# A change to a kernel

A Trainium2 kernel in raw Bass. Each change is traced through the code before it is run; then its result is given, and at the end why.

## The inputs

From the reference program:

~~~python
kernel_name = 'mk_xattn_ffn_d2_seqx_r8_d75ab4'
~~~

The reference program's inputs, by name, type and shape:

~~~text
x: float32 [4, 512, 128]
ctx_1024: float32 [4, 77, 128]
L0_xattn_Wq: float32 [128, 1024]
L0_xattn_Wk: float32 [128, 1024]
L0_xattn_Wv: float32 [128, 1024]
L0_xattn_Wo: float32 [1024, 128]
L0_ffn_Wq: float32 [512, 128]
L0_ffn_keys: float32 [4, 128, 2, 64]
L0_ffn_down_embed: float32 [2048, 128]
L0_ffn_up_embed: float32 [2048, 128]
L0_ffn_Wg: float32 [512, 128]
L0_ffn_Wu: float32 [512, 128]
L0_ffn_Wd: float32 [128, 512]
L1_xattn_fm_w: float32 [8, 8]
L1_xattn_fm_b: float32 [8]
L1_xattn_fc_w: float32 [128, 256]
L1_xattn_fc_b: float32 [128]
L1_ffn_gate_w: float32 [64, 128]
L1_ffn_gate_bias: float32 [64]
L1_ffn_We_gate: float32 [64, 128, 64]
L1_ffn_We_up: float32 [64, 128, 64]
L1_ffn_We_down: float32 [64, 64, 128]
L1_ffn_Ws_gate: float32 [128, 64]
L1_ffn_Ws_up: float32 [128, 64]
L1_ffn_Ws_down: float32 [64, 128]
~~~

## The kernel

This version passes the check below. Parts that the changes do not touch are left out, as marked.

~~~python
import concourse.bass as bass
from concourse import mybir
from contextlib import ExitStack
import numpy as np
F32 = mybir.dt.float32
F32R = mybir.dt.float32r
ALU = mybir.AluOpType
ACT = mybir.ActivationFunctionType
AX = mybir.AxisListType.X
P = 128
BATCH, SEQ, D = 4, 512, 128
TOKENS = BATCH * SEQ
TILES = TOKENS // P
PER_BATCH = SEQ // P
KEYS = 77
CTX = BATCH * KEYS
HEADS = 16
ALL_KEYS = HEADS * KEYS
KEY_CHUNKS = (ALL_KEYS + P - 1) // P
# ... lines 20 to 22 left out
SIM_HEADS, SUBKEYS, TOPK = 4, 128, 8
# ... lines 24 to 27 left out
MOE_E, MOE_F = 64, 64
PAIRS = MOE_E // 2
GROUPS, GROUP_E, TOP_GROUPS = 8, 8, 4
TW_SCALE = 2.5
BIG = 1e30
class Memory:
    def __init__(self, nc, stack, name):
        self.nc, self.stack, self.name = nc, stack, name
    def sb(self, name, shape, dt=F32):
        return self.stack.enter_context(self.nc.sbuf_tensor(f"{self.name}_{name}", list(shape), dt))
    def bank(self, name):
        return self.stack.enter_context(self.nc.psum_tensor(f"{self.name}_{name}", [P, 512], F32))
    def sem(self, name):
        return self.stack.enter_context(self.nc.semaphore(f"{self.name}_{name}"))
class Chain:
    def __init__(self, eng, sem, base=0):
        self.eng, self.sem, self.base, self.n = eng, sem, base, 0
    def link(self, instruction):
        self.n += 1
        instruction.then_inc(self.sem, 1)
        self.eng.wait_ge(self.sem, self.base + self.n)
class Norm:
    def __init__(self, nc, m, x, xnT, ident, eps):
        self.nc, self.x, self.xnT, self.ident, self.eps = nc, x, xnT, ident, eps
        self.xn = m.sb("xn", [P, TILES, D])
        self.stats = m.sb("stats", [P, TILES, 6])
        self.moments = m.sb("moments", [P, TILES, 2])
        self.sd, self.rstd = m.sb("sd", [P, TILES]), m.sb("rstd", [P, TILES])
        self.banks = [m.bank(f"xn_turned{i}") for i in range(2)]
        self.stats_ready, self.moments_ready, self.sd_ready, self.rstd_ready, self.xn_ready, self.turned, self.kept = (
            m.sem(n) for n in ("stats_ready", "moments_ready", "sd_ready", "rstd_ready", "xn_ready", "xn_turned", "xn_kept"))
    def vector(self, dve):
# ... lines 60 to 66 stand in the diff
        last.then_inc(self.stats_ready, 1)
        dve.wait_ge(self.stats_ready, 1)
# ... lines 69 to 74 stand in the diff
    def vector_scale(self, t):
        scaled = self.nc.vector.tensor_scalar(self.xn[:, t, :], self.x[:, t, :], self.moments[:, t, 0:1], self.rstd[:, t:t + 1], ALU.subtract, ALU.mult)
        if t % 4 == 3:
            scaled.then_inc(self.xn_ready, 1)
    def scalar_deviation(self, act):
        act.wait_ge(self.moments_ready, 1)
        self.nc.scalar.activation(self.sd[:, :], self.moments[:, :, 1], ACT.Sqrt, bias=self.eps[:, 0:1]).then_inc(self.sd_ready, 1)
    def tensor(self, pe):
        for g in range(4):
            pe.wait_ge(self.xn_ready, g + 1)
            if g >= 2:
                pe.wait_ge(self.kept, g - 1)
            for i in range(4):
                last = self.nc.tensor.transpose(self.banks[g % 2][:, P * i:P * i + P], self.xn[:, 4 * g + i, :], self.ident[:, :])
            last.then_inc(self.turned, 1)
    def scalar_keep(self, act):
        for g in range(4):
            act.wait_ge(self.turned, g + 1)
            self.nc.scalar.activation(self.xnT[:, 512 * g:512 * g + 512], self.banks[g % 2][:, :], ACT.Copy).then_inc(self.kept, 1)
def layer_norm(nc, name, x, xnT, ident, eps):
    with ExitStack() as stack:
        norm = Norm(nc, Memory(nc, stack, name), x, xnT, ident, eps)
        block = stack.enter_context(nc.Block())
        @block.vector
        def _(dve):
            norm.vector(dve)
        @block.scalar
        def _(act):
            norm.scalar_deviation(act)
            norm.scalar_keep(act)
        @block.tensor
        def _(pe):
            norm.tensor(pe)
def attention(nc, m, stack, x, source, ident, keyT, value, scale, pieces):
# ... lines 109 to 111 left out
    turn_bank, out_bank = m.bank("turn"), m.bank("out")
    neg_top = m.sb("neg_top", [P, 2, HEADS])
    EXPS = 4
    exps = m.sb("exps", [P, EXPS, PADDED_KEYS])
    sums = m.sb("sums", [P, EXPS, HEADS])
    inverse = m.sb("inverse", [P, 2, HEADS])
    probsT = m.sb("probsT", [P, 2, KEY_CHUNKS, P])
    queries_ready = m.sem("queries_ready")
    CREDIT = 2
    AHEAD = 2
    scores_ready, neg_top_ready, exps_ready, inverse_ready, probs_ready = (
        m.sem(n) for n in ("scores_ready", "neg_top_ready", "exps_ready", "inverse_ready", "probs_ready"))
    ROUNDS = [range(4 * r, min(4 * r + 4, KEY_CHUNKS)) for r in range(3)]
    R = len(ROUNDS)
    turned, kept, out_ready, out_added, padded = (m.sem(n) for n in ("turned", "kept", "out_ready", "out_added", "padded"))
    block = stack.enter_context(nc.Block())
# ... lines 128 to 137 left out
    def _(pool):
        nc.gpsimd.memset(exps[:, :, ALL_KEYS:PADDED_KEYS], 0.0).then_inc(padded, 1)
    @block.tensor
    def _(pe):
        pe.sem_inc(turned, R * EXPS)
# ... lines 143 to 153 left out
        def turn(b, k, r):
# ... lines 155 to 184 left out
    def _(act):
# ... lines 186 to 190 left out
        def exponentials(b, k, more):
# ... lines 192 to 194 left out
            for bank, (first, heads) in enumerate(BANK_HEADS):
                for i in range(heads):
                    h = first + i
                    last = nc.scalar.activation(exps[:, k % EXPS, KEYS * h:KEYS * h + KEYS],
                                                scores_bank[k % 2][bank][:, KEYS * i:KEYS * i + KEYS], ACT.Exp,
                                                bias=neg_top[:, k % 2, h:h + 1], accum_out=sums[:, k % EXPS, h:h + 1])
# ... lines 201 to 209 left out
    def _(dve):
# ... lines 211 to 227 left out
        def keep(b, k, r):
# ... lines 229 to 235 left out
        def add(b, k):
# ... lines 237 to 253 left out
class Early:
    SHAPES = dict(
        features=dict(fm=[P, 8], fb=[P, 1], fcT=[P, 2, D], by16=[P, 8], by8=[P, 16], sign=[P, 1], fcb=[P, D]),
        ffn=dict(wgT=[P, INTER], wuT=[P, INTER], wdT=[P, INTER // P, D], downT=[P, EXPERTS], up=[P, E_CHUNKS, D]),
        gating=dict(gate_w=[P, MOE_E], bias=[P, MOE_E], half_id=[P, MOE_E]))
# ... lines 259 to 267 left out
    def wait(self, eng, stage):
        eng.wait_ge(self.loaded[stage], self.needed[stage])
def dense_setup(nc, mk, io, x, xnT, ident, eps, ctxT, keyT, value, early):
    with ExitStack() as stack:
        m = Memory(nc, stack, "a0s")
        norm = Norm(nc, m, x, xnT, ident, eps)
# ... lines 274 to 281 left out
        proj, kv_kept, folded, keys_kept, values_kept, turned, turned_kept = (
            m.sem(n) for n in ("proj", "kv_kept", "folded", "keys_kept", "values_kept", "turned", "turned_kept"))
        TURNS = BATCH * KEY_CHUNKS // 4
        block = stack.enter_context(nc.Block())
        @block.sync
        def _(sp):
            sp.dma_start(wk[:, :], io["Wk"]).then_inc(k_loaded, 16)
            for w, name in ((wqT, "WqT"), (wo, "Wo")):
                for half in range(2):
                    rows = slice(64 * half, 64 * half + 64)
                    sp.dma_start(w[rows, half:HEADS:2, :], io[name][rows]).then_inc(fold_loaded, 16)
            sp.dma_start(x[:, :, :], io["x"]).then_inc(x_loaded, 16)
            sp.dma_start(ident[:, :], io["ident"]).then_inc(ident_loaded, 16)
            early.load(sp)
        @block.gpsimd
        def _(pool):
            nc.gpsimd.memset(eps[:, :], EPS).then_inc(eps_ready, 1)
            nc.gpsimd.memset(valueT[:, :, ALL_KEYS:PADDED_KEYS], 0.0).then_inc(padded, 1)
        @block.tensor
        def _(pe):
# ... lines 302 to 333 left out
        def _(act):
            act.dma_start(ctxT[:, :], io["ctxT"]).then_inc(k_loaded, 16)
            act.dma_start(wv[:, :], io["Wv"]).then_inc(v_loaded, 16)
            for n in range(16):
                act.wait_ge(proj, n + 1)
                nc.scalar.activation((kT, vT)[n % 2][:, n // 2, :], banks[n % NB][:, 0:CTX], ACT.Copy).then_inc(kv_kept, 1)
            act.wait_ge(eps_ready, 1)
            norm.scalar_deviation(act)
            keys = keyT[:, :].rearrange("p (b h k) -> p b h k", b=BATCH, h=HEADS)
            for n in range(0, 2 * HEADS, 2):
                act.wait_ge(folded, n + 1)
                nc.scalar.activation(keys[:, :, n // 2, :], banks[n % NB][:, 0:CTX].rearrange("p (b k) -> p b k", b=BATCH), ACT.Copy).then_inc(keys_kept, 1)
            norm.scalar_keep(act)
            keep_turned(nc, act, value, banks, turned, turned_kept, TURNS)
        @block.vector
        def _(dve):
            for w in (wqT, wo):
                nc.vector.memset(w[0:64, 1:HEADS:2, :], 0.0)
                last = nc.vector.memset(w[64:P, 0:HEADS:2, :], 0.0)
            last.then_inc(zeroed, 1)
            dve.wait_ge(x_loaded, 16)
            norm.vector_moments(dve)
            values = valueT[:, :, 0:ALL_KEYS].rearrange("p b (h k) -> p b h k", h=HEADS)
            for n in range(1, 2 * HEADS, 2):
                dve.wait_ge(folded, n + 1)
                nc.vector.tensor_copy(values[:, :, n // 2, :], banks[n % NB][:, 0:CTX].rearrange("p (b k) -> p b k", b=BATCH)).then_inc(values_kept, 1)
                norm.vector_scale(n // 2)
def keep_turned(nc, act, value, banks, turned, turned_kept, turns):
    for t in range(turns):
        act.wait_ge(turned, t + 1)
        nc.scalar.activation(value[:, 4 * D * t:4 * D * t + 4 * D], banks[t % len(banks)][:, :], ACT.Copy).then_inc(turned_kept, 1)
def dense_attention(nc, io, x, xnT, ident, eps, ctxT, early):
    with ExitStack() as keep:
        mk = Memory(nc, keep, "a0")
        keyT = mk.sb("keyT", [P, BATCH * ALL_KEYS])
# ... lines 369 to 374 left out
FEATURE_CHUNKS = 2
def feature_setup(nc, io, x, xnT, ident, eps, ctxT, keyT, value, spread, signed_bias, early, sim_w):
    CH = FEATURE_CHUNKS
    with ExitStack() as stack:
        m = Memory(nc, stack, "a1s")
        norm = Norm(nc, m, x, xnT, ident, eps)
        NB = 6
        fm, fb, fcT, by16, by8, sign = (early.tensors["features"][n] for n in ("fm", "fb", "fcT", "by16", "by8", "sign"))
        wq, keysT = m.sb("wq", [P, SIM_HEADS, D]), m.sb("keysT", [P, SIM_HEADS, SUBKEYS])
        minus_fm = m.sb("minus_fm", [P, 8])
        features = m.sb("features", [P, CH, CTX])
        valueT = m.sb("valueT", [P, BATCH, PADDED_KEYS])
        banks = [m.bank(f"b{i}") for i in range(NB)]
        loaded, sims_folded, sims_kept, minus_ready, spread_ready, z_ready, features_ready, keys_ready, folded, folded_kept, turned, turned_kept, padded = (
            m.sem(n) for n in ("loaded", "sims_folded", "sims_kept", "minus_ready", "spread_ready", "z_ready", "features_ready", "keys_ready", "folded",
                               "folded_kept", "turned", "turned_kept", "padded"))
        TURNS = BATCH * KEY_CHUNKS // 4
        half = 4 * KEYS
        block = stack.enter_context(nc.Block())
        @block.sync
        def _(sp):
            sp.dma_start(wq[:, :, :], io["ffn_wq"]).then_inc(loaded, 16)
            sp.dma_start(keysT[:, :, :], io["keysT"]).then_inc(loaded, 16)
        @block.gpsimd
        def _(pool):
            nc.gpsimd.memset(valueT[:, :, ALL_KEYS:PADDED_KEYS], 0.0).then_inc(padded, 1)
        @block.vector
        def _(dve):
            def spread_out():
                nc.vector.tensor_scalar(minus_fm[:, :], fm[:, :], -1.0, None, ALU.mult).then_inc(minus_ready, 1)
                dve.wait_ge(minus_ready, 1)
                s4 = spread[:, :].rearrange("p (h s e) -> p h s e", h=HEADS, s=2)
                for s, w in enumerate((fm, minus_fm)):
                    nc.vector.tensor_tensor(s4[:, :, s, :], w[:, :].unsqueeze(1).broadcast_to([P, HEADS, 8]),
                                            by8[:, :].unsqueeze(2).broadcast_to([P, HEADS, 8]), ALU.mult)
# ... lines 410 to 425 stand in the diff
            pe.wait_ge(spread_ready, 1)
            for ch in range(CH):
                nc.tensor.matmul(banks[ch][:, 0:CTX], spread[:, P * ch:P * ch + P], ctxT[:, :], start=True, stop=True).then_inc(z_ready, 1)
            pe.wait_ge(loaded, 32)
            for p in range(2):
                rows = slice(64 * p, 64 * p + 64)
# ... lines 432 to 438 stand in the diff
                b, i = n // 4, n % 4
                pe.wait_ge(keys_ready, b + 1)
                if n >= NB:
# ... lines 442 to 447 stand in the diff
                if t >= NB:
                    pe.wait_ge(turned_kept, t - NB + 1)
                for i in range(4):
                    b, c = (4 * t + i) // KEY_CHUNKS, (4 * t + i) % KEY_CHUNKS
                    last = nc.tensor.transpose(banks[t % NB][:, P * i:P * i + P], valueT[:, b, P * c:P * c + P], ident[:, :])
                last.then_inc(turned, 1)
        @block.scalar
        def _(act):
            for ch in range(CH):
                act.wait_ge(z_ready, ch + 1)
                nc.scalar.activation(features[:, ch, :], banks[ch][:, 0:CTX], ACT.Exp, bias=signed_bias[:, 0:1]).then_inc(features_ready, 1)
            for p in range(2):
# ... lines 460 to 469 stand in the diff
    with ExitStack() as keep:
        mk = Memory(nc, keep, "a1")
        features = mk.sb("features", [P, CH, TOKENS])
        with ExitStack() as stack:
            m = Memory(nc, stack, "a1q")
            fcb = early.tensors["features"]["fcb"]
            banks = [m.bank(f"z{i}") for i in range(8)]
            z_ready = m.sem("z_ready")
            block = stack.enter_context(nc.Block())
            @block.vector
            def _(dve):
                early.wait(dve, "features")
                nc.vector.tensor_tensor(x[:, :, :], x[:, :, :], fcb[:, :].unsqueeze(1).broadcast_to([P, TILES, D]), ALU.add)
            @block.tensor
            def _(pe):
                for n in range(8):
                    nc.tensor.matmul(banks[n][:, :], spread[:, P * (n % CH):P * (n % CH) + P], xnT[:, SEQ * (n // CH):SEQ * (n // CH) + SEQ],
                                     start=True, stop=True).then_inc(z_ready, 1)
            @block.scalar
            def _(act):
                for n in range(8):
                    act.wait_ge(z_ready, n + 1)
                    nc.scalar.activation(features[:, n % CH, SEQ * (n // CH):SEQ * (n // CH) + SEQ], banks[n][:, :], ACT.Exp, bias=signed_bias[:, 0:1])
# ... lines 493 to 496 left out
def product_key_ffn(nc, x, xnT, ident, early, sim_w):
    wgT, wuT, wdT, downT, up = (early.tensors["ffn"][n] for n in ("wgT", "wuT", "wdT", "downT", "up"))
    with ExitStack() as stack:
# ... lines 500 to 502 left out
        PAIR_T = 2 * P
        STREAMS = 3
        Y, X, TOPS = 0, SIM_HEADS * SUBKEYS, SIM_HEADS * (SUBKEYS + ROWS)
# ... lines 506 to 509 left out
        best = m.sb("best", [P, 2, SIM_HEADS, TOPK])
        shifted, ex = m.sb("shifted", [P, 2, WIDTH]), m.sb("ex", [P, 2, WIDTH])
        pairs = m.sb("pairs", [P, SIM_HEADS, TOPK * TOPK])
        picked = m.sb("picked", [P, SIM_HEADS, TOPK])
        total, inverse = m.sb("total", [P, SIM_HEADS]), m.sb("inverse", [P, SIM_HEADS])
# ... lines 515 to 523 left out
        tokens_ready, sims_ready, shifted_ready, ex_ready, selected, diag_ready = (
            m.sem(n) for n in ("tokens_ready", "sims_ready", "shifted_ready", "ex_ready", "selected", "diag_ready"))
        FEEDS, SILUS = 12, 10
        feed_ready, silu_ready, hidden_ready = (m.sem(n) for n in ("feed_ready", "silu_ready", "hidden_ready"))
        prod_ready, prod_used, kept_ready, weight_ready, mixed_ready = (
            m.sem(n) for n in ("prod_ready", "prod_used", "kept_ready", "weight_ready", "mixed_ready"))
        out_ready, out_added, best_ready, own_ready, select_chain, keep_chain = (
            m.sem(n) for n in ("out_ready", "out_added", "best_ready", "own_ready", "select_chain", "keep_chain"))
# ... lines 532 to 536 left out
        SELECT_LINKS = 4
        KEEP_LINKS = 4 + (1 in OWN)
        block = stack.enter_context(nc.Block())
        @block.tensor
        def _(pe):
# ... lines 542 to 619 left out
        def _(act):
# ... lines 621 to 631 left out
            def silus(q, i):
                pair = q * 2 + i
                for s in range(SILUS):
# ... lines 635 to 639 left out
                    bank = feed_bank[s % 3][:, :].rearrange("p (c t) -> p c t", t=PAIR_T)
# ... lines 641 to 672 left out
        def _(pool):
            def diagonals(q, k):
                n = q * T + k
                pool.wait_ge(selected, n + 1)
                if k >= 2:
                    pool.wait_ge(weight_ready, (n - 1) * 2)
                r = inverse[:, 0:SIM_HEADS]
                streams = [P, 1, P]
                nc.gpsimd.tensor_tensor(diag[:, k % 2, 0:1, :], ident[:, :].unsqueeze(1), r[:, 0:1].unsqueeze(2).broadcast_to(streams), ALU.mult)
                nc.gpsimd.tensor_tensor(diag[:, k % 2, 1:STREAMS, :], ident[:, :].unsqueeze(1).broadcast_to([P, 2, P]),
                                        r[:, 2:4].unsqueeze(2).broadcast_to([P, 2, P]), ALU.mult).then_inc(diag_ready, 1)
            diagonals(0, 0)
            diagonals(0, 1)
            diagonals(0, 2)
            diagonals(0, 3)
            with pool.Fori(1, TILES // T) as q:
                for k in range(T):
                    diagonals(q, k)
        @block.vector
        def _(dve):
            tt = nc.vector.tensor_tensor
# ... lines 694 to 716 left out
            def select(q, k):
                n = q * T + k
                chain = Chain(dve, select_chain, n * SELECT_LINKS)
# ... lines 720 to 734 left out
            def keep_picked(q, k, half):
                n = q * T + k
                chain = Chain(dve, keep_chain, n * KEEP_LINKS + half)
# ... lines 738 to 757 left out
                nc.vector.scalar_tensor_tensor(both, prod[:, half, 1, :], ratio[:, 0:1], both, op0=ALU.mult, op1=ALU.add).then_inc(prod_used, 1)
# ... lines 759 to 766 left out
                if own:
                    last.then_inc(keep_chain, 1)
                    dve.wait_ge(keep_chain, chain.base + 2)
# ... lines 770 to 772 left out
                nc.vector.scalar_tensor_tensor(unclipped_w[:, :, :], unclipped[:, :, :], -1.0, inverse[:, :].unsqueeze(1).broadcast_to([P, 2, SIM_HEADS]),
                                               op0=ALU.mult, op1=ALU.mult, accum_out=minus_sum[:, :]).then_inc(keep_chain, 1)
                dve.wait_ge(keep_chain, chain.base + (2 + extra))
                nc.vector.tensor_scalar(clip_add[:, :], minus_sum[:, :], float(SIM_HEADS), total[:, 0:1], ALU.add, ALU.mult).then_inc(keep_chain, 1)
                dve.wait_ge(keep_chain, chain.base + (3 + extra))
                tt(both[:, HALF - 1:HALF], both[:, HALF - 1:HALF], clip_add[:, :], ALU.add).then_inc(kept_ready, 1)
# ... lines 779 to 788 left out
            def join(q, i):
                pair = q * 2 + i
                for s in range(2):
                    dve.wait_ge(feed_ready, pair * FEEDS + (SILUS + s + 1))
                    gates = hidden[:, i % 2, 2 * s:2 * s + 2, :]
                    tt(gates, gates,
                       feed_bank[(SILUS + s) % 3][:, :].rearrange("p (c t) -> p c t", t=PAIR_T), ALU.mult).then_inc(hidden_ready, 1)
            def add(q, k):
# ... lines 797 to 799 left out
                tt(row, row, out_bank[:, 0:D], ALU.add).then_inc(out_added, 1)
# ... lines 801 to 821 left out
            with dve.Fori(0, TILES // T - 1) as q:
                for k in range(1, T + 1):
                    step(q, k)
            for k in range(1, T):
                step(TILES // T - 1, k, ahead=k < T - 2)
            mix(TILES // T - 1, T - 1, 1)
            add(TILES // T - 1, T - 1)
def expert_ffn(nc, io, x, xnT, ident, out, early):
    with ExitStack() as keep:
# ... lines 831 to 909 stand in the diff
            NG = TOKENS // 512
            STEP = 2 * NG
            LOOPS = PAIRS // 2
            LAG = 2
            RING = 4
            tok_hi, tok_lo = m.sb("tok_hi", [P, TOKENS], F32R), m.sb("tok_lo", [P, TOKENS], F32R)
            raw = m.sb("raw", [P, 2, W])
            one, one_ready = m.sb("one", [P, 1]), m.sem("one_ready")
# ... lines 918 to 922 left out
            g_bank, u_bank, c_bank = m.bank("g"), m.bank("u"), m.bank("c")
            y_bank = [m.bank(f"y{i}") for i in range(NG)]
            t_bank = m.bank("t")
            raw_loaded = [m.sem(f"raw{i}_loaded") for i in range(2)]
            tok_hi_ready, tok_lo_ready, w_hi_ready, w_ready = (m.sem(n) for n in ("tok_hi_ready", "tok_lo_ready", "w_hi_ready", "w_ready"))
            g_ready, u_ready, c_ready, silu_ready, gu_ready, hid_ready, hi_ready, lo_ready, hid_used = (
                m.sem(n) for n in ("g_ready", "u_ready", "c_ready", "silu_ready", "gu_ready", "hid_ready", "hi_ready", "lo_ready", "hid_used"))
            y_ready, y_kept, turned, x_ready, stored = (m.sem(n) for n in ("y_ready", "y_kept", "turned", "x_ready", "stored"))
# ... lines 931 to 937 left out
            def _(sp):
                def load(pair, slot, src):
                    sp.dma_start(raw[:, slot, :], src).then_inc(raw_loaded[slot], 16)
                load(0, 0, io["shared"])
                load(1, 1, io["pairs"][:, 0:W])
                def reload(turn, slot, pair):
                    sp.wait_ge(w_ready, turn - 1)
                    load(turn, slot, io["pairs"][:, bass.ds(pair * W, W)])
                with sp.Fori(0, LOOPS - 1) as i:
                    for slot in range(2):
                        reload(i * 2 + (2 + slot), slot, i * 2 + (1 + slot))
                reload(PAIRS, 0, PAIRS - 1)
                for g in range(NG):
                    sp.wait_ge(x_ready, g + 1)
                    sp.dma_start(out[:, 4 * g:4 * g + 4, :], x[:, 4 * g:4 * g + 4, :]).then_inc(stored, 16)
                sp.wait_ge(stored, 16 * NG)
            @block.gpsimd
            def _(pool):
                def split(pair, slot, loads, free):
                    pool.wait_ge(raw_loaded[slot], loads)
                    if free is not None:
                        pool.wait_ge(hid_used, free)
                    nc.gpsimd.tensor_tensor(w_hi[:, slot, :], raw[:, slot, :], one[:, :].broadcast_to([P, W]), ALU.mult).then_inc(w_hi_ready, 1)
                    pool.wait_ge(w_hi_ready, pair + 1)
                    return nc.gpsimd.tensor_tensor(w_lo[:, slot, :], raw[:, slot, :], w_hi[:, slot, :].bitcast(F32), ALU.subtract)
                nc.gpsimd.memset(one[:, :], 1.0).then_inc(one_ready, 1)
                pool.wait_ge(one_ready, 1)
                split(0, 0, 16, None).then_inc(w_ready, 1)
                with pool.Fori(0, LOOPS) as i:
                    for s in range(2):
                        slot = (1 + s) % 2
                        pair = i * 2 + (1 + s)
                        free = i * STEP + (NG if s else 1)
                        split(pair, slot, (i + 1 + s) * 16, free)
                        nc.gpsimd.tensor_copy(spread[:, slot, :, :], half_id[:, bass.ds((i * 2 + s) * 2, 2)].unsqueeze(2).broadcast_to([P, 2, MOE_F])).then_inc(w_ready, 1)
            @block.tensor
            def _(pe):
# ... lines 975 to 979 left out
                def up(base, n, pair, shared=False):
# ... lines 981 to 986 left out
                    split_product(g_bank[:, :], (slot, slice(0, P)), hi, lo, True, True).then_inc(g_ready, 1)
                    if not (shared and n == 0):
                        pe.wait_ge(gu_ready, base + n)
                    split_product(u_bank[:, :], (slot, slice(P, 2 * P)), hi, lo, True, True).then_inc(u_ready, 1)
                    if not shared:
                        pe.wait_ge(hid_ready, base + n)
                        nc.tensor.matmul(c_bank[:, :], spread[:, slot, :, :].rearrange("p a f -> p (a f)"),
                                         combT[:, 512 * g:512 * g + 512], start=True, stop=True).then_inc(c_ready, 1)
                def down(base, n, shared=False, stop=False):
                    g, slot = n % NG, (n // NG + (0 if shared else 1)) % 2
                    pe.wait_ge(lo_ready, base + (n + 1))
                    split_product(y_bank[g][:, :], (slot, slice(2 * P, 3 * P)), hid_hi[:, n % RING, :], hid_lo[:, n % RING, :],
                                  shared, stop).then_inc(hid_used, 1)
# ... lines 1000 to 1005 stand in the diff
                            up(NG, n - NG, 1)
                        if n >= LAG:
                            down(0, n - LAG, shared=True)
                def step(base, pair):
                    for n in range(STEP):
                        k = n + LAG
                        up(base, k, pair + k // NG)
                        down(base, n)
                def last_step(base, pair):
                    for n in range(STEP):
                        k = n + LAG
# ... lines 1017 to 1022 stand in the diff
                        last = nc.tensor.matmul(y_bank[g][:, P * i:P * i + P], x[:, 4 * g + i, :], ident[:, :], start=False, stop=(i == 3))
                    last.then_inc(y_ready, 1)
                for g in range(NG):
                    pe.wait_ge(y_kept, g + 1)
                    if g:
                        pe.wait_ge(x_ready, g)
                    for i in range(4):
                        t = 4 * g + i
                        last = nc.tensor.transpose(t_bank[:, P * i:P * i + P], yT[:, P * t:P * t + P], ident[:, :])
                    last.then_inc(turned, 1)
            @block.scalar
            def _(act):
                def silu(base, n, first=False):
                    act.wait_ge(g_ready, base + (n + 1))
                    if not first:
                        act.wait_ge(gu_ready, base + (n - 1))
                    nc.scalar.activation(gate[:, n % 2, :], g_bank[:, :], ACT.Silu).then_inc(silu_ready, 1)
                def high(base, n, first=False):
                    act.wait_ge(hid_ready, base + (n + 1))
# ... lines 1042 to 1051 stand in the diff
                            high(0, n - 1, first=True)
                def step(base, pair):
                    for n in range(STEP):
                        silu(base, n)
                        high(base, n - 1)
# ... lines 1057 to 1062 stand in the diff
                    nc.scalar.activation(yT[:, 512 * g:512 * g + 512], y_bank[g][:, :], ACT.Copy).then_inc(y_kept, 1)
            @block.vector
            def _(dve):
                def hidden(base, n, shared=False):
                    dve.wait_ge(silu_ready, base + (n + 1))
                    dve.wait_ge(u_ready, base + (n + 1))
                    nc.vector.tensor_tensor(gu[:, n % 2, :], gate[:, n % 2, :], u_bank[:, :], ALU.mult).then_inc(gu_ready, 1)
                    dve.wait_ge(gu_ready, base + (n + 1))
                    if shared:
                        nc.vector.tensor_copy(hid[:, n % 2, :], gu[:, n % 2, :]).then_inc(hid_ready, 1)
                    else:
                        dve.wait_ge(c_ready, base + (n + 1 - NG))
                        nc.vector.tensor_tensor(hid[:, n % 2, :], gu[:, n % 2, :], c_bank[:, :], ALU.mult).then_inc(hid_ready, 1)
# ... lines 1076 to 1084 stand in the diff
                            low(0, n - 1)
                def step(base, pair):
                    for n in range(STEP):
                        hidden(base, n)
                        low(base, n - 1)
# ... lines 1090 to 1095 stand in the diff
                    nc.vector.tensor_copy(x[:, 4 * g:4 * g + 4, :], t_bank[:, :].rearrange("p (t d) -> p t d", t=4)).then_inc(x_ready, 1)
def program(nc, io, out, stop=9):
    with ExitStack() as stack:
        m = Memory(nc, stack, "main")
        x = m.sb("x", [P, TILES, D])
        xnT = m.sb("xnT", [P, TOKENS])
        ctxT = m.sb("ctxT", [P, CTX])
        ident = m.sb("ident", [P, P])
        eps = m.sb("eps", [P, 1])
        early = Early(Memory(nc, stack, "early"), io)
        sim_w = m.sb("sim_w", [P, 2, SIM_HEADS * SUBKEYS])
        dense_attention(nc, io, x, xnT, ident, eps, ctxT, early)
        with ExitStack() as layer1:
            m1 = Memory(nc, layer1, "layer1")
            keyT, value = m1.sb("keyT", [P, BATCH * ALL_KEYS]), m1.sb("value", [P, BATCH * KEY_CHUNKS * D])
            spread, signed_bias = m1.sb("spread", [P, FEATURE_CHUNKS * P]), m1.sb("signed_bias", [P, 1])
            if stop > 1:
                feature_setup(nc, io, x, xnT, ident, eps, ctxT, keyT, value, spread, signed_bias, early, sim_w)
# ... lines 1114 to 1120 left out
        else:
            with ExitStack() as s:
                stored = Memory(nc, s, "st").sem("stored")
                block = s.enter_context(nc.Block())
                @block.sync
                def _(sp):
                    sp.dma_start(out, x[:, :, :]).then_inc(stored, 16)
                    sp.wait_ge(stored, 16)
def kernel(**inputs):
# ... lines 1130 to 1142 left out
    laid = {
# ... lines 1144 to 1161 left out
        "bias": np.tile(a["L1_ffn_gate_bias"], (P, 1)),
# ... lines 1163 to 1172 left out
    io = {k: nc.dram_tensor(f"in_{k}", v.shape, F32, kind="ExternalInput").ap() for k, v in laid.items()}
# ... lines 1174 to 1178 left out
~~~

## The check

Each version is built for the chip and then run in the instruction-level simulator with its race detector on. The run must end, and the outputs must be finite and agree with the reference within bounds. A version can fail by a data race, a semaphore race, a deadlock, NaN or inf, wrong values, a read of memory that it has not written, or a refusal by the build. The simulator fills memory that was never written with NaN and refuses most reads of bytes that still belong to an earlier tile.

## Change 1, to the kernel above

~~~diff
--- before.py
+++ after.py
@@ -60,7 +60,7 @@
         self.vector_moments(dve)
         for t in range(TILES):
             self.vector_scale(t)
-    def vector_moments(self, dve):
+    def vector_moments(self, dve, meanwhile=None):
         nc = self.nc
         for t in range(TILES):
             last = nc.vector.bn_stats(self.stats[:, t, :], self.x[:, t, :])
@@ -69,6 +69,8 @@
         for t in range(TILES):
             last = nc.vector.bn_aggr(self.moments[:, t, :], self.stats[:, t, :])
         last.then_inc(self.moments_ready, 1)
+        if meanwhile:
+            meanwhile()
         dve.wait_ge(self.sd_ready, 1)
         nc.vector.reciprocal(self.rstd[:, :], self.sd[:, :]).then_inc(self.rstd_ready, 1)
         dve.wait_ge(self.rstd_ready, 1)
@@ -410,16 +412,19 @@
                 nc.vector.tensor_tensor(signed_bias[:, :], fb[:, :], sign[:, :], ALU.mult).then_inc(spread_ready, 1)
             early.wait(dve, "features")
             spread_out()
-            norm.vector(dve)
-            dve.wait_ge(features_ready, CH)
-            k4 = keyT[:, :].rearrange("p (b h k) -> p b h k", b=BATCH, h=HEADS)
-            f4 = features[:, :, :].rearrange("p c (b k) -> p c b k", b=BATCH)
-            for b in range(BATCH):
-                for ch in range(CH):
-                    last = nc.vector.tensor_tensor(k4[:, b, 8 * ch:8 * ch + 8, :],
-                                                   f4[:, ch, b, :].unsqueeze(1).broadcast_to([P, 8, KEYS]),
-                                                   by16[:, :].unsqueeze(2).broadcast_to([P, 8, KEYS]), ALU.mult)
-                last.then_inc(keys_ready, 1)
+            def spread_keys():
+                dve.wait_ge(features_ready, CH)
+                k4 = keyT[:, :].rearrange("p (b h k) -> p b h k", b=BATCH, h=HEADS)
+                f4 = features[:, :, :].rearrange("p c (b k) -> p c b k", b=BATCH)
+                for b in range(BATCH):
+                    for ch in range(CH):
+                        last = nc.vector.tensor_tensor(k4[:, b, 8 * ch:8 * ch + 8, :],
+                                                       f4[:, ch, b, :].unsqueeze(1).broadcast_to([P, 8, KEYS]),
+                                                       by16[:, :].unsqueeze(2).broadcast_to([P, 8, KEYS]), ALU.mult)
+                    last.then_inc(keys_ready, 1)
+            norm.vector_moments(dve, spread_keys)
+            for t in range(TILES):
+                norm.vector_scale(t)
         @block.tensor
         def _(pe):
             early.wait(pe, "features")
@@ -432,7 +437,6 @@
                 for h in range(SIM_HEADS):
                     last = nc.tensor.matmul(banks[2 + p][:, SUBKEYS * h:SUBKEYS * h + SUBKEYS], wq[rows, h, :], keysT[rows, h, :], start=True, stop=True)
                 last.then_inc(sims_folded, 1)
-            norm.tensor(pe)
             pe.wait_ge(sims_kept, 2)
             pe.wait_ge(features_ready, CH)
             for n in range(4 * BATCH):
@@ -442,6 +446,7 @@
                     pe.wait_ge(folded_kept, n - NB + 1)
                 nc.tensor.matmul(banks[n % NB][:, 0:half], fcT[:, i // 2, :], keyT[:, b * ALL_KEYS + half * i:b * ALL_KEYS + half * i + half],
                                  start=True, stop=True).then_inc(folded, 1)
+            norm.tensor(pe)
             pe.wait_ge(folded_kept, 4 * BATCH)
             pe.wait_ge(padded, 1)
             for t in range(TURNS):
@@ -460,10 +465,10 @@
                 act.wait_ge(sims_folded, p + 1)
                 nc.scalar.activation(sim_w[:, p, :], banks[2 + p][:, :], ACT.Copy).then_inc(sims_kept, 1)
             norm.scalar_deviation(act)
-            norm.scalar_keep(act)
             for n in range(4 * BATCH):
                 act.wait_ge(folded, n + 1)
                 nc.scalar.activation(valueT[:, n // 4, half * (n % 4):half * (n % 4) + half], banks[n % NB][:, 0:half], ACT.Copy).then_inc(folded_kept, 1)
+            norm.scalar_keep(act)
             keep_turned(nc, act, value, banks, turned, turned_kept, TURNS)
 def feature_attention(nc, x, xnT, ident, keyT, value, spread, signed_bias, early):
     CH = FEATURE_CHUNKS
@@ -831,79 +836,73 @@
         mk = Memory(nc, keep, "f1")
         combT = mk.sb("combT", [P, TOKENS], F32R)
         gate_w, bias, half_id = (early.tensors["gating"][n] for n in ("gate_w", "bias", "half_id"))
-        with ExitStack() as stack:
-            m = Memory(nc, stack, "f1g")
-            wide = [P, TILES, MOE_E]
-            score, biased, masked, sel = (m.sb(n, wide) for n in ("score", "biased", "masked", "sel"))
-            hi_lo = m.sb("hi_lo", [P, TILES, 2, MOE_E], F32R)
-            tour = [m.sb(f"tour{i}", [P, TILES, GROUPS, 4]) for i in range(6)]
-            group_score, group_top, mask = (m.sb(n, [P, TILES, GROUPS]) for n in ("group_score", "group_top", "mask"))
-            picked = m.sb("picked", [P, TILES, 8])
-            total, inverse = m.sb("total", [P, TILES]), m.sb("inverse", [P, TILES])
-            logit_bank = [m.bank(f"logit{i}") for i in range(2)]
-            turn_bank = [m.bank(f"turn{i}") for i in range(4)]
-            chain, logits_ready, exp_ready, comb_ready, turned = (m.sem(n) for n in ("chain", "logits_ready", "exp_ready", "comb_ready", "turned"))
-            block = stack.enter_context(nc.Block())
-            @block.tensor
-            def _(pe):
-                early.wait(pe, "gating")
-                for t in range(TILES):
-                    i = nc.tensor.matmul(logit_bank[t // 8][:, MOE_E * (t % 8):MOE_E * (t % 8) + MOE_E], xnT[:, P * t:P * t + P], gate_w[:, :], start=True, stop=True)
-                i.then_inc(logits_ready, 1)
-                pe.wait_ge(comb_ready, 1)
-                for t in range(TILES):
-                    i = nc.tensor.transpose(turn_bank[t // 4][:, P * (t % 4):P * (t % 4) + P],
-                                            hi_lo[:, t, :, :].rearrange("p s e -> p (s e)").bitcast(F32), ident[:, :])
-                i.then_inc(turned, 1)
-            @block.scalar
-            def _(act):
-                act.wait_ge(logits_ready, 1)
-                for i in range(2):
-                    last = nc.scalar.activation(score[:, 8 * i:8 * i + 8, :], logit_bank[i][:, :].rearrange("p (t e) -> p t e", e=MOE_E), ACT.Sigmoid)
-                last.then_inc(exp_ready, 1)
-                act.wait_ge(turned, 1)
-                for i in range(4):
-                    nc.scalar.activation(combT[:, 512 * i:512 * i + 512], turn_bank[i][:, :], ACT.Copy)
-            @block.vector
-            def _(dve):
-                k = Chain(dve, chain)
-                tt, ts = nc.vector.tensor_tensor, nc.vector.tensor_scalar
-                early.wait(dve, "gating")
-                dve.wait_ge(exp_ready, 1)
-                k.link(tt(biased[:, :, :], score[:, :, :], bias[:, :].unsqueeze(1).broadcast_to(wide), ALU.add))
-                b4 = biased[:, :, :].rearrange("p t (g e) -> p t g e", e=GROUP_E)
-                flat = [t[:, :, :, :].rearrange("p t g e -> p (t g) e") for t in tour]
-                b3 = b4.rearrange("p t g e -> p (t g) e")
-                best, next_, low, keep_best, keep_next = flat[0], flat[1], flat[2], flat[3], flat[4]
-                tt(best, b3[:, :, 0:4], b3[:, :, 4:8], ALU.max)
-                k.link(tt(next_, b3[:, :, 0:4], b3[:, :, 4:8], ALU.min))
-                for n in (2, 1):
-                    a, c = slice(0, n), slice(n, 2 * n)
-                    tt(low[:, :, a], best[:, :, a], best[:, :, c], ALU.min)
-                    tt(keep_best[:, :, a], best[:, :, a], best[:, :, c], ALU.max)
-                    k.link(tt(keep_next[:, :, a], next_[:, :, a], next_[:, :, c], ALU.max))
-                    k.link(tt(next_[:, :, a], low[:, :, a], keep_next[:, :, a], ALU.max))
-                    best, keep_best = keep_best, best
-                k.link(tt(group_score[:, :, :].rearrange("p t g -> p (t g)").unsqueeze(2), best[:, :, 0:1], next_[:, :, 0:1], ALU.add))
-                for t in range(TILES):
-                    last = nc.vector.max(group_top[:, t, :], group_score[:, t, :])
-                k.link(last)
-                k.link(tt(mask[:, :, :], group_score[:, :, :], group_top[:, :, TOP_GROUPS - 1:TOP_GROUPS].broadcast_to([P, TILES, GROUPS]), ALU.is_ge))
-                k.link(ts(mask[:, :, :], mask[:, :, :], 1.0, BIG, ALU.subtract, ALU.mult))
-                k.link(tt(masked[:, :, :].rearrange("p t (g e) -> p (t g) e", e=GROUP_E), b3,
-                          mask[:, :, :].rearrange("p t g -> p (t g)").unsqueeze(2).broadcast_to([P, TILES * GROUPS, GROUP_E]), ALU.add))
-                for t in range(TILES):
-                    last = nc.vector.max(picked[:, t, :], masked[:, t, :])
-                k.link(last)
-                k.link(tt(sel[:, :, :], masked[:, :, :], picked[:, :, 7:8].broadcast_to(wide), ALU.is_ge))
-                k.link(tt(sel[:, :, :], sel[:, :, :], score[:, :, :], ALU.mult))
-                k.link(nc.vector.tensor_reduce(total[:, :], sel[:, :, :], AX, ALU.add))
-                k.link(ts(total[:, :], total[:, :], 1e-20, None, ALU.add))
-                k.link(nc.vector.reciprocal(inverse[:, :], total[:, :]))
-                k.link(ts(inverse[:, :], inverse[:, :], TW_SCALE, None, ALU.mult))
-                k.link(tt(sel[:, :, :], sel[:, :, :], inverse[:, :].unsqueeze(2).broadcast_to(wide), ALU.mult))
-                k.link(nc.vector.tensor_copy(hi_lo[:, :, 0, :], sel[:, :, :]))
-                tt(hi_lo[:, :, 1, :], sel[:, :, :], hi_lo[:, :, 0, :].bitcast(F32), ALU.subtract).then_inc(comb_ready, 1)
+        m = Memory(nc, keep, "f1g")
+        wide = [P, TILES, MOE_E]
+        score, biased, masked, sel = (m.sb(n, wide) for n in ("score", "biased", "masked", "sel"))
+        hi_lo = m.sb("hi_lo", [P, TILES, 2, MOE_E], F32R)
+        tour = [m.sb(f"tour{i}", [P, TILES, GROUPS, 4]) for i in range(6)]
+        group_score, group_top, mask = (m.sb(n, [P, TILES, GROUPS]) for n in ("group_score", "group_top", "mask"))
+        picked = m.sb("picked", [P, TILES, 8])
+        total, inverse = m.sb("total", [P, TILES]), m.sb("inverse", [P, TILES])
+        chain, logits_ready, exp_ready, comb_ready, turned, comb_kept = (m.sem(n) for n in ("chain", "logits_ready", "exp_ready", "comb_ready", "turned", "comb_kept"))
+        def gate_tensor(pe, logit_bank, turn_bank):
+            early.wait(pe, "gating")
+            for t in range(TILES):
+                i = nc.tensor.matmul(logit_bank[t // 8][:, MOE_E * (t % 8):MOE_E * (t % 8) + MOE_E], xnT[:, P * t:P * t + P], gate_w[:, :], start=True, stop=True)
+            i.then_inc(logits_ready, 1)
+            pe.wait_ge(comb_ready, 1)
+            for t in range(TILES):
+                i = nc.tensor.transpose(turn_bank[t // 4][:, P * (t % 4):P * (t % 4) + P],
+                                        hi_lo[:, t, :, :].rearrange("p s e -> p (s e)").bitcast(F32), ident[:, :])
+            i.then_inc(turned, 1)
+        def gate_scalar(act, logit_bank, turn_bank):
+            act.wait_ge(logits_ready, 1)
+            for i in range(2):
+                last = nc.scalar.activation(score[:, 8 * i:8 * i + 8, :], logit_bank[i][:, :].rearrange("p (t e) -> p t e", e=MOE_E), ACT.Sigmoid)
+            last.then_inc(exp_ready, 1)
+            act.wait_ge(turned, 1)
+            for i in range(4):
+                last = nc.scalar.activation(combT[:, 512 * i:512 * i + 512], turn_bank[i][:, :], ACT.Copy)
+            last.then_inc(comb_kept, 1)
+        def gate_vector(dve):
+            k = Chain(dve, chain)
+            tt, ts = nc.vector.tensor_tensor, nc.vector.tensor_scalar
+            early.wait(dve, "gating")
+            dve.wait_ge(exp_ready, 1)
+            k.link(tt(biased[:, :, :], score[:, :, :], bias[:, :].unsqueeze(1).broadcast_to(wide), ALU.add))
+            b4 = biased[:, :, :].rearrange("p t (g e) -> p t g e", e=GROUP_E)
+            flat = [t[:, :, :, :].rearrange("p t g e -> p (t g) e") for t in tour]
+            b3 = b4.rearrange("p t g e -> p (t g) e")
+            best, next_, low, keep_best, keep_next = flat[0], flat[1], flat[2], flat[3], flat[4]
+            tt(best, b3[:, :, 0:4], b3[:, :, 4:8], ALU.max)
+            k.link(tt(next_, b3[:, :, 0:4], b3[:, :, 4:8], ALU.min))
+            for n in (2, 1):
+                a, c = slice(0, n), slice(n, 2 * n)
+                tt(low[:, :, a], best[:, :, a], best[:, :, c], ALU.min)
+                tt(keep_best[:, :, a], best[:, :, a], best[:, :, c], ALU.max)
+                k.link(tt(keep_next[:, :, a], next_[:, :, a], next_[:, :, c], ALU.max))
+                k.link(tt(next_[:, :, a], low[:, :, a], keep_next[:, :, a], ALU.max))
+                best, keep_best = keep_best, best
+            k.link(tt(group_score[:, :, :].rearrange("p t g -> p (t g)").unsqueeze(2), best[:, :, 0:1], next_[:, :, 0:1], ALU.add))
+            for t in range(TILES):
+                last = nc.vector.max(group_top[:, t, :], group_score[:, t, :])
+            k.link(last)
+            k.link(tt(mask[:, :, :], group_score[:, :, :], group_top[:, :, TOP_GROUPS - 1:TOP_GROUPS].broadcast_to([P, TILES, GROUPS]), ALU.is_ge))
+            k.link(ts(mask[:, :, :], mask[:, :, :], 1.0, BIG, ALU.subtract, ALU.mult))
+            k.link(tt(masked[:, :, :].rearrange("p t (g e) -> p (t g) e", e=GROUP_E), b3,
+                      mask[:, :, :].rearrange("p t g -> p (t g)").unsqueeze(2).broadcast_to([P, TILES * GROUPS, GROUP_E]), ALU.add))
+            for t in range(TILES):
+                last = nc.vector.max(picked[:, t, :], masked[:, t, :])
+            k.link(last)
+            k.link(tt(sel[:, :, :], masked[:, :, :], picked[:, :, 7:8].broadcast_to(wide), ALU.is_ge))
+            k.link(tt(sel[:, :, :], sel[:, :, :], score[:, :, :], ALU.mult))
+            k.link(nc.vector.tensor_reduce(total[:, :], sel[:, :, :], AX, ALU.add))
+            k.link(ts(total[:, :], total[:, :], 1e-20, None, ALU.add))
+            k.link(nc.vector.reciprocal(inverse[:, :], total[:, :]))
+            k.link(ts(inverse[:, :], inverse[:, :], TW_SCALE, None, ALU.mult))
+            k.link(tt(sel[:, :, :], sel[:, :, :], inverse[:, :].unsqueeze(2).broadcast_to(wide), ALU.mult))
+            k.link(nc.vector.tensor_copy(hi_lo[:, :, 0, :], sel[:, :, :]))
+            tt(hi_lo[:, :, 1, :], sel[:, :, :], hi_lo[:, :, 0, :].bitcast(F32), ALU.subtract).then_inc(comb_ready, 1)
         with ExitStack() as stack:
             m = Memory(nc, stack, "f1e")
             W = 3 * P
@@ -1000,6 +999,8 @@
                 def first_step():
                     pe.wait_ge(tok_lo_ready, 1)
                     for n in range(NG + LAG):
+                        if n == LAG:
+                            pe.wait_ge(comb_kept, 1)
                         if n < NG:
                             up(0, n, 0, shared=True)
                         else:
@@ -1017,6 +1018,7 @@
                         if k < STEP:
                             up(base, k, pair + k // NG)
                         down(base, n)
+                gate_tensor(pe, [c_bank, t_bank], y_bank)
                 steps(pe, first_step, step, last_step)
                 for g in range(NG):
                     for i in range(4):
@@ -1042,10 +1044,11 @@
                     if not first:
                         act.wait_ge(hid_used, base + (n + 2 - RING))
                     nc.scalar.activation(hid_hi[:, n % RING, :], hid[:, n % 2, :], ACT.Copy).then_inc(hi_ready, 1)
-                def first_step():
+                def token_split():
                     for i in range(NG):
                         last = nc.scalar.activation(tok_hi[:, 512 * i:512 * i + 512], xnT[:, 512 * i:512 * i + 512], ACT.Copy)
                     last.then_inc(tok_hi_ready, 1)
+                def first_step():
                     for n in range(NG):
                         silu(0, n, first=(n < 2))
                         if n:
@@ -1057,6 +1060,8 @@
                 def last_step(base, pair):
                     step(base, pair)
                     high(base, STEP - 1)
+                token_split()
+                gate_scalar(act, [c_bank, t_bank], y_bank)
                 steps(act, first_step, step, last_step)
                 for g in range(NG):
                     act.wait_ge(y_ready, g + 1)
@@ -1076,9 +1081,10 @@
                 def low(base, n):
                     dve.wait_ge(hi_ready, base + (n + 1))
                     nc.vector.tensor_tensor(hid_lo[:, n % RING, :], hid[:, n % 2, :], hid_hi[:, n % RING, :].bitcast(F32), ALU.subtract).then_inc(lo_ready, 1)
-                def first_step():
+                def token_split():
                     dve.wait_ge(tok_hi_ready, 1)
                     nc.vector.tensor_tensor(tok_lo[:, :], xnT[:, :], tok_hi[:, :].bitcast(F32), ALU.subtract).then_inc(tok_lo_ready, 1)
+                def first_step():
                     for n in range(NG):
                         hidden(0, n, shared=True)
                         if n:
@@ -1090,6 +1096,8 @@
                 def last_step(base, pair):
                     step(base, pair)
                     low(base, STEP - 1)
+                token_split()
+                gate_vector(dve)
                 steps(dve, first_step, step, last_step)
                 for g in range(NG):
                     dve.wait_ge(turned, g + 1)
~~~

### Trace

1. The hunks, in the diff's order:
 - `vector_moments` gains `meanwhile`, called between the `moments_ready` increment and the `sd_ready` wait.
 - `feature_setup`, Vector: the `keyT` products become `spread_keys`, run as that callback; `vector_scale` runs afterwards.
 - `feature_setup`, Tensor: `norm.tensor(pe)` moves from before the 16 fold matmuls to after them.
 - `feature_setup`, Scalar: `norm.scalar_keep(act)` moves behind the 16 `valueT` copies.
 - `expert_ffn`: the gating block dissolves. Its tensors stay on `keep`, its banks are dropped, its code becomes `gate_tensor`, `gate_scalar` and `gate_vector`, and a semaphore `comb_kept` is added.
 - Expert block, Tensor: `gate_tensor(pe, [c_bank, t_bank], y_bank)` precedes `steps`, with a `comb_kept` wait at `n == LAG`.
 - Expert block, Scalar and Vector: `token_split`, then the gate function, then `steps`.

2. Does `feature_setup` deadlock? Vector posts `spread_ready` and `moments_ready`, then waits `features_ready` 2. Tensor makes the z products after `spread_ready`, and Scalar makes both features from them without needing Vector again. Scalar then takes `sims_folded`, and `scalar_deviation` needs only `moments_ready`, already posted. `sd_ready` follows while Vector makes keys. Folds wait `keys_ready` b+1 for b = 0..3 and, from n = 6, `folded_kept` n-5, which Scalar supplies. Then `norm.tensor` waits `xn_ready` 1..4, and `kept` 1 and 2 come from `scalar_keep`, placed after the folds on Scalar. No cycle.

3. Are banks safe in the new order? Folds n = 0, 1 write the z banks after `pe.wait_ge(features_ready, CH)`; n = 2, 3 write the sims banks after `pe.wait_ge(sims_kept, 2)`. The norm owns two further banks, 6 + 2 = 8. The late `turn` transposes still follow `folded_kept` 16. Vector's `vector_scale` reads `moments` and `rstd` behind `rstd_ready`. Closed. `dense_setup` calls `vector_moments(dve)` with the default None, so its order is unaltered.

4. Does the space hold with gating tensors kept alive? Gating: four of 4096 bytes, `hi_lo` 8192, `tour` 12288, three of 512, `picked` 512, two of 64, total 39040 bytes per partition. The expert tensors are partly in lines left out, so no exact total can be formed; the printed ones (`tok_hi`, `tok_lo`, `raw`, `combT`) are tens of KiB against about 208 KiB usable. No printed line shows an overflow. PSUM: g, u, c, four y (NG = 2048/512 = 4), t make 8 banks, and the gating banks are borrowed from them.

5. Are the borrowed banks ordered? Logits go to `c_bank` and `t_bank`; Scalar's Sigmoid reads both before `exp_ready`. Gate transposes fill `y_bank[0..3]`, and Scalar copies them to `combT` before `comb_kept`. At n = 0, 1 Tensor touches only the g and u banks in `up(..., shared=True)`. At n = 2 it waits `comb_kept` 1 before `down(0, 0, shared=True)` writes `y_bank[0]`. `c_bank` and `combT` are first used at n = NG = 4, after that wait. The first y products pass `shared` as the start flag, so stale transposed values are overwritten. Closed by `pe.wait_ge(comb_kept, 1)`.

6. Does Pool still see `half_id` loaded, the block barrier being gone? Its `tensor_copy` follows `split(1, ...)` with free = 0*STEP + 1, so it waits `hid_used` 1, posted by Tensor's `down`, which follows `early.wait(pe, "gating")` in `gate_tensor`. Closed.

7. Can the gating phase hang? Scalar posts `tok_hi_ready`, then waits `logits_ready` from Tensor. Vector makes `tok_lo`, then waits `exp_ready`, runs the chain and posts `comb_ready`. Tensor transposes, and Scalar copies. No wait turns back.

8. Which semaphores do the gate functions use? They are nested functions, and they read `turned`, `chain`, `comb_ready` and others from `expert_ffn` when called. The gating part binds `chain, logits_ready, exp_ready, comb_ready, turned, comb_kept`. Later in the same function, ahead of the engine programs, stands the unchanged line `y_ready, y_kept, turned, x_ready, stored = (m.sem(n) ...)`. A `with` body opens no Python scope, so `turned` is rebound to `f1e_turned`. The calls come afterwards, inside the engine bodies. Formerly the gating block consumed its own `turned` before the rebinding.

9. What values result? Tensor's `i.then_inc(turned, 1)` in `gate_tensor` raises `f1e_turned` to 1. Scalar's `act.wait_ge(turned, 1)` waits on the same object, so gating itself still works. At the end Tensor's four groups raise it to 2, 3, 4, 5. Vector's tail is `dve.wait_ge(turned, g + 1)`, that is 1, 2, 3, 4. Each wait is therefore one increment too early.

10. Does another wait protect the tail? At g = 0 Vector passes at once with the value 1 left from gating. It has finished its last `low`, which orders it only behind `hi_ready`. It runs `tensor_copy(x[:, 0:4, :], t_bank[...])` and posts `x_ready` 1. Meanwhile Tensor must still do its last `down`s, which wait `lo_ready`, then the residual matmuls that read `x[:, 4 * g + i, :]`, then wait `y_kept` 1 and write `t_bank` by transposes for g = 0. Nothing orders Vector's write of `x[:, 0:4, :]` with Tensor's reads of those bytes, nor its read of `t_bank` with the g = 0 transposes. The `if g: pe.wait_ge(x_ready, g)` guard skips g = 0.

11. And for g = 1? Vector waits 2, posted by the transposes of g = 0, and copies group 0's result into `x[:, 4:8, :]`. Tensor enters g = 1 on `x_ready` 1, already posted by the premature copy, and writes `t_bank` while Vector reads it. The last, g = 3, gets group 2's data. The Trainium skill says the engines run in parallel and synchronise only through semaphores, and that two engines on one PSUM bank and quadrant collide.

12. Is it instead a semaphore race? All increments of `turned` come from Tensor in program order, and the first is always the gate's. The gate's increment to 1 is ordered before Vector's later waits through `comb_kept` and the shared steps. No wait can be met by either of two increments; it is simply met one stage early. What is unordered is the memory.

13. Weighing: setup order, borrowed banks and the gating handshake hold. The fault is the rebound `turned`, present on every schedule. It would also leave wrong values in `out`, but the unordered accesses to `x` and `t_bank` are met first, by the race detector. Forecast: a data race at the output tail of `expert_ffn`.

Verdict before the run: it fails with a data race (chance of passing: 4 in 100).

### Result

The version failed with a data race.

~~~text
RaceCondition: Single-core race (core 0)
READ(main_x) without proper synchronization with prior op WRITE(main_x) which is DVE instruction #1659, but this READ is only synchronized with DVE instructions through #1658.
Prior Instruction I-6393 : DVE TensorCopy wait:S[f1e_turned]>=1 out=[dt.float32@main_x_set:[[2048, 128], [1, 512]]] in=[dt.float32@f1e_t_set:[[512, 128], [1, 512]]]  update:S[f1e_x_ready]++1
Current Instruction I-5912 :  PE Matmult out=[dt.float32@f1e_y0_set:[[512, 128], [1, 128]]] in=[dt.float32@main_ident_set:[[128, 128], [1, 128]], dt.float32@main_x_set:[[2048, 128], [1, 128]]] start_tensor_calc=False stop_tensor_calc=False tile_size=(128, 128) tile_position=(0, 0) 
~~~

## Trying a fix

Steps 8 to 10 found this: I-6393 is the tail's g = 0 copy into `x`, passing `f1e_turned` >= 1 on the gate's increment; I-5912 is a residual matmul reading `x`. The gate needs its own semaphore name; no other printed gate name is rebound before its call.

~~~diff
--- before.py
+++ after.py
@@ -845,5 +845,5 @@
         picked = m.sb("picked", [P, TILES, 8])
         total, inverse = m.sb("total", [P, TILES]), m.sb("inverse", [P, TILES])
-        chain, logits_ready, exp_ready, comb_ready, turned, comb_kept = (m.sem(n) for n in ("chain", "logits_ready", "exp_ready", "comb_ready", "turned", "comb_kept"))
+        chain, logits_ready, exp_ready, comb_ready, comb_turned, comb_kept = (m.sem(n) for n in ("chain", "logits_ready", "exp_ready", "comb_ready", "comb_turned", "comb_kept"))
         def gate_tensor(pe, logit_bank, turn_bank):
             early.wait(pe, "gating")
@@ -855,5 +855,5 @@
                 i = nc.tensor.transpose(turn_bank[t // 4][:, P * (t % 4):P * (t % 4) + P],
                                         hi_lo[:, t, :, :].rearrange("p s e -> p (s e)").bitcast(F32), ident[:, :])
-            i.then_inc(turned, 1)
+            i.then_inc(comb_turned, 1)
         def gate_scalar(act, logit_bank, turn_bank):
             act.wait_ge(logits_ready, 1)
@@ -861,5 +861,5 @@
                 last = nc.scalar.activation(score[:, 8 * i:8 * i + 8, :], logit_bank[i][:, :].rearrange("p (t e) -> p t e", e=MOE_E), ACT.Sigmoid)
             last.then_inc(exp_ready, 1)
-            act.wait_ge(turned, 1)
+            act.wait_ge(comb_turned, 1)
             for i in range(4):
                 last = nc.scalar.activation(combT[:, 512 * i:512 * i + 512], turn_bank[i][:, :], ACT.Copy)
~~~

The gate now raises and waits on `comb_turned`, so `turned` starts the tail at 0 and each wait for g + 1 is met by group g's transposes, which follow the residual matmuls and `y_kept`. The semaphore count is unchanged, and the build already accepted the space. The remaining risk is a left-out line that rebinds another gate name, or a fault in the tail that this race hid; both look unlikely. Chance of passing: 92 in 100.

The patched version passed the check.

The run confirms that with `comb_turned` the race is gone and no second fault shows; it was in the simulator, and the patched version was not run on a chip. The patch cures the fault: the tail's waits of 1 to 4 now count only the tail's own transposes. It gives up no overlap and no part of the change. Renaming the later `turned`, used in the tail alone, is another place to mend; that was not run.

## Why change 1 failed

The deciding rule is Python's late binding, read from the code: a nested function looks up an enclosing name when it is called, and a `with` body opens no scope. Before the change the gate's engine bodies ran in their own block, before the later line rebound `turned`, so the two uses had two semaphores.

A chip would be harmed too: the skill pages say engines synchronise only through semaphores, and the early copy puts stale `t_bank` data into `x`, which `out` is stored from. That is not run.

The trace in hindsight. The forecast was right, by the right cause. Steps 8 to 10 decided it, and they hold. The first result settles that the race detector meets the `x` pair first; the `t_bank` overlap and the wrong group data of steps 10 and 11 were not shown by a run, and the patched version has neither, since both come from the shared count. Step 4's space doubt rested on left-out lines; the program was built and simulated, so it fitted. The closures of steps 2, 3 and 5 to 7 agree with the patched version, which keeps those orders and passed.

To carry over. When a scoped block is turned into nested functions called later, check every name they read, semaphores above all, for a rebinding in the enclosing function between definition and call, and recount the waits on the shared object.
